# A change to a kernel

A Trainium2 kernel in raw Bass. Each change is traced through the code before it is run; then its result is given, and at the end why.

## The inputs

The reference program's inputs, by name, type and shape:

~~~text
x: float32 [1, 1024, 128]
ctx_1024: float32 [1, 6404, 128]
g_xattn: float32 [1]
g_ffn: float32 [1]
L0_xattn_Wq: float32 [128, 128]
L0_xattn_Wkv: float32 [16, 128]
L0_xattn_Wc: float32 [128, 128]
L0_ffn_rW1: float32 [128, 512]
L0_ffn_rb1: float32 [512]
L0_ffn_rW2: float32 [512, 512]
L0_ffn_rb2: float32 [512]
L0_ffn_rW3: float32 [512, 8]
L0_ffn_rb3: float32 [8]
L0_ffn_eW1: float32 [8, 128, 512]
L0_ffn_eb1: float32 [8, 512]
L0_ffn_eW2: float32 [8, 512, 128]
L0_ffn_eb2: float32 [8, 128]
~~~

## The kernel

This version passes the check below. Parts that the changes do not touch are left out, as marked.

~~~python
from contextlib import ExitStack
import concourse.bass as bass
from concourse import mybir
F32 = mybir.dt.float32
F32R = mybir.dt.float32r
BF16 = mybir.dt.bfloat16
U32 = mybir.dt.uint32
ALU = mybir.AluOpType
ACT = mybir.ActivationFunctionType
AX = mybir.AxisListType
P = 128
D = 128
TOK = 1024
NT = TOK // P
M = 6404
PAIRS = M // 2
NKV = -(-PAIRS // P)
TAIL = PAIRS - (NKV - 1) * P
H, DH = 16, 8
HALF = 512
NL = TOK // HALF
SCALE = 1.0 / (DH ** 0.5)
EPS = 1e-5
HID = 4 * D
KH = HID // P
E, TOPK = 8, 2
CAP = int(TOK / E * 1.25)
SLOTS = E * CAP
NS = SLOTS // P
NG, GH = 4, 4
RS = 32
W = 256
NQ = TOK // W
TQ = W // P
HB = HALF // W
NCH = 8
CH_ENDS = [2 * -(-PAIRS * (c + 1) // (2 * NCH)) for c in range(NCH)]
CHUNKS = [(0 if c == 0 else CH_ENDS[c - 1], CH_ENDS[c]) for c in range(NCH)]
CHUNK = max(e - b for b, e in CHUNKS)
MID = CHUNKS[NCH // 2][0]
NKG = -(-PAIRS // HALF)
LOWEST = -3.0e38
LEAD = 5
FAR = 16384.0
def program(nc, x, ctx_mem, g_xattn, g_ffn, Wq, Wkv, Wc, rW1, rb1, rW2, rb2, rW3, rb3, eW1, eb1, eW2, eb2, out):
    kv = ctx_mem.rearrange("a m d -> (a m) d")
    kv_pairs = ctx_mem.rearrange("a (r two) d -> (a r) (two d)", two=2)
    xf = x.rearrange("a l d -> (a l) d")
    outf = out.rearrange("a l d -> (a l) d")
    with ExitStack() as stack:
        def sb(name, shape, dt=F32):
            return stack.enter_context(nc.sbuf_tensor(name, shape, dt))
        def sem(name):
            return stack.enter_context(nc.semaphore(name))
        ps = stack.enter_context(nc.psum_tensor("ps", [P, 8 * HALF], F32))
        def bank(b, n=1):
            return ps[:, b * HALF:(b + n) * HALF]
# ... lines 58 to 60 left out
        x_sb = sb("x_sb", [P, NT, D])
        consts = sb("consts", [P, HALF])
        C_WQ, C_WC, C_WKV, C_B, C_ROW = 0, 128, 256, 272, 320
        gates = sb("gates", [P, 2])
        xn = sb("xn", [P, NT, D])
        xnT = sb("xnT", [P, TOK])
        x1 = sb("x1", [P, NT, D])
        stats = sb("stats", [P, NT, 6])
        mv = sb("mv", [P, NT, 2])
        var_eps = sb("var_eps", [P, NT])
        rstd = sb("rstd", [P, NT])
        minus_half = sb("minus_half", [P, NT])
# ... lines 73 to 83 left out
        def sba(name, shape, dt=F32):
            return attention.enter_context(nc.sbuf_tensor(name, shape, dt))
# ... lines 86 to 98 left out
        with ExitStack() as early:
            gain = early.enter_context(nc.sbuf_tensor("gain", [P, 3, CHUNK], F32))
            q_nat = early.enter_context(nc.sbuf_tensor("q_nat", [P, NT, D], F32))
            q_a = early.enter_context(nc.sbuf_tensor("q_a", [P, HALF], F32R))
            pick_p = early.enter_context(nc.sbuf_tensor("pick_p", [P, NT, P], BF16))
            q_x = early.enter_context(nc.sbuf_tensor("q_x", [P, HALF], F32))
        k_blk = sba("k_blk", [P, GH, TOK], F32R)
        q_hi = sba("q_hi", [P, TOK], F32R)
        q_lo = sba("q_lo", [P, TOK], F32R)
# ... lines 108 to 174 left out
        with ExitStack() as hidden:
            h1 = hidden.enter_context(nc.sbuf_tensor("h1", [P, KH, TOK], F32))
            h2 = hidden.enter_context(nc.sbuf_tensor("h2", [P, KH, TOK], F32))
# ... lines 178 to 219 left out
        eo = sb("eo", [P, NS, 2, D], F32R)
        acc = sb("acc", [P, NT, D])
        fin = sb("fin", [P, NT, D])
        s_x = sem("x_loaded"); s_kv = [sem(f"kv_loaded{j}") for j in range(6)]
        s_small = sem("small_loaded"); s_wql = sem("wq_loaded"); s_w = sem("weights_loaded")
        s_const = sem("pool_consts");
        s_cT = sem("consts_transposed"); s_cs = sem("consts_copied")
        s_ve = sem("variance_ready"); s_rstd = sem("rstd_ready"); s_xn = sem("xn_ready")
        s_xT = sem("xn_transposed"); s_xTs = sem("xnT_copied"); s_qp = sem("q_projected")
        s_qhi = sem("q_hi_ready"); s_qlo = sem("q_lo_ready")
# ... lines 230 to 243 left out
        s_dve = sem("dve_step"); s_dveb = sem("dve_attention_step"); s_pool = sem("pool_step")
# ... lines 245 to 254 left out
        s_cmb = sem("combined"); s_acc = sem("rows_added"); s_fin = sem("out_rows_ready"); s_out = sem("out_stored")
        block = stack.enter_context(nc.Block())
        KV_PIECE = 5
        done_with = [[t for t in range(NS) if e * CAP < (t + 1) * P <= (e + 1) * CAP] for e in range(E)]
        groups = [e for e in range(E) if done_with[e]]
        combine_at = lambda i: ((0, 1, 2, 7)[i // 2] * HALF + (i % 2) * 2 * D)
        def turns(c):
            upto = [2 * -(-e // HALF) for _, e in CHUNKS] + [2 * NKG]
            return range(0 if c < 0 else upto[c], upto[c + 1])
        def max_jobs(T):
            units = H // (2 if T <= 4 else 1)
            jobs = []
            for i in range(NT):
                jobs += [(i, u) for u in range(units)]
                if i:
                    jobs.insert(len(jobs) - units + 1, (i - 1, None))
            return jobs + [(NT - 1, None)]
        def by_rise(T, m):
            return max_jobs(T)[m][1] is not None and m in jobs_at(T, -1)
        def place_of(T, m):
            return m % (4 if m in jobs_at(T, -1) else 2)
        def rises_before(T, m):
            return sum(by_rise(T, k) for k in range(m))
        def heads_of(T, unit):
            hu = 2 if T <= 4 else 1
            g, j = divmod(unit * hu, GH)
            return g, j, j + hu
        def max_turns(T):
            jobs = max_jobs(T)
            return [jobs.index((TQ * (q + 1) - 1, None)) + 1 for q in range(NQ)]
        def jobs_at(T, step):
            n, steps = len(max_jobs(T)), NQ * NG * T
            def upto(x):
                return min(n, max_turns(T)[0] + LEAD + -(-(x + 1) * n // steps))
            return range(0 if step < 0 else upto(step - 1), upto(step))
        HIDDEN_AT = {0: [(1, 0)], 1: [(1, 1), (1, 2)], 2: [(1, 3)], 4: [(2, 0)], 6: [(2, 1)], 8: [(2, 2)]}
        def by_count(eng, emit):
            with eng.register("rows_" + str(eng.engine).split(".")[-1]) as reg:
                eng.wait_ge(s_count, 1)
                eng.reg_load(reg, n_rows[0:1, 0:1])
                n = eng.snap(reg, min_val=1, max_val=TOK)
                with eng.If(n <= 3 * P):
                    emit(3)
                with eng.Else():
                    with eng.If(n <= 4 * P):
                        emit(4)
                    with eng.Else():
                        emit(NT)
        @block.sync
        def _(sp):
            sp.dma_start(x_sb[:], xf.rearrange("(t p) d -> p t d", p=P)).then_inc(s_x, 16)
            for j in range(5):
                rows = kv_pairs[j * KV_PIECE * P:(j + 1) * KV_PIECE * P, :]
                sp.dma_start(kv_nat[:, j * KV_PIECE:(j + 1) * KV_PIECE].rearrange("p t two d -> p t (two d)"),
                             rows.rearrange("(t p) d -> p t d", p=P)).then_inc(s_kv[j], 16)
            sp.dma_start(kv_nat[0:TAIL, NKV - 1].rearrange("p two d -> p (two d)"),
                         kv_pairs[(NKV - 1) * P:PAIRS, :]).then_inc(s_kv[5], 16)
            sp.dma_start(rw1_sb[:], rW1).then_inc(s_w, 16)
            sp.dma_start(rw2_sb[:], rW2.rearrange("(k p) n -> p k n", p=P)).then_inc(s_w, 16)
            sp.dma_start(rw3_sb[:], rW3.rearrange("(k p) n -> p k n", p=P)).then_inc(s_w, 16)
            sp.dma_start(ew1_sb[:], eW1.rearrange("e c h -> c e h")).then_inc(s_w, 16)
            sp.dma_start(ew2_sb[:], eW2.rearrange("e (k p) c -> p e k c", p=P)).then_inc(s_w, 16)
            def minus_max_rows(T):
                for q, done in enumerate(max_turns(T)):
                    sp.wait_ge(s_p1u, done)
                    cols = slice(q * W, (q + 1) * W)
                    for r, src in ((3 * DH, nm_hi), (3 * DH + 1, nm_lo)):
                        sp.dma_start(q_rows[r:P:RS, :, cols].bitcast(F32), src[:, cols].bitcast(F32)
                                     ).then_inc(s_nmrow[q], 16)
            by_count(sp, minus_max_rows)
            for c in range(NT // 2):
                sp.wait_ge(s_fin, 2 * c + 2)
                sp.dma_start(outf[2 * c * P:2 * (c + 1) * P, :].rearrange("(t p) d -> p t d", p=P),
                             fin[:, 2 * c:2 * c + 2, :]).then_inc(s_out, 16)
            sp.wait_ge(s_out, 16 * NT // 2)
        @block.gpsimd
        def _(pool):
            n = [0]
            def link(ins):
                n[0] += 1
                ins.then_inc(s_pool, 1)
                pool.wait_ge(s_pool, n[0])
            link(pool.memset(ident[:], 0.0))
            pool.affine_select(out=ident[:], in_=ident[:], compare_op=ALU.not_equal, fill=1.0, base=0,
                               pattern=[[-1, P]], channel_multiplier=1).then_inc(s_const, 1)
            link(pool.memset(ones[:], 1.0))
            pool.affine_select(out=below[:], in_=ones[:], compare_op=ALU.is_gt, fill=0.0, base=0,
                               pattern=[[1, P]], channel_multiplier=-1).then_inc(s_const, 1)
            link(pool.memset(minus_half[:], -0.5))
            for j in range(6):
                pool.wait_ge(s_kv[j], 16)
                r, tiles = (P, slice(j * KV_PIECE, (j + 1) * KV_PIECE)) if j < 5 else (TAIL, slice(NKV - 1, NKV))
                pool.tensor_tensor(kv_nat[0:r, tiles, 1, :], kv_nat[0:r, tiles, 1, :], kv_nat[0:r, tiles, 0, :],
                                   ALU.subtract).then_inc(s_kd, 1)
                if j == 0:
                    pool.wait_ge(s_ve, 1)
                    pool.tensor_tensor(rstd[:], var_eps[:], minus_half[:], ALU.pow).then_inc(s_rstd, 1)
            link(pool.iota(iota8_i[:], pattern=[[1, E]], base=0, channel_multiplier=0))
            pool.tensor_copy(iota8[:], iota8_i[:]).then_inc(s_const, 1)
            link(pool.memset(not_earlier[:], 0.0))
            link(pool.affine_select(out=not_earlier[:], in_=not_earlier[:], compare_op=ALU.is_gt, fill=-FAR,
# ... lines 356 to 371 left out
            link(pool.memset(wq_rep[:], 0.0))
            pool.memset(wk_rep[:], 0.0).then_inc(s_const, 1)
            link(pool.memset(all_b[:], 1.0))
            link(pool.tensor_copy(below_b[:], below[:]))
# ... lines 376 to 380 left out
            def low_queries(k):
                g, half = k // NL, k % NL
                pool.wait_ge(s_qa, k + 1)
                pool.tensor_tensor(q_rows[:, g, half * HALF:(half + 1) * HALF], q_x[:], q_a[:].bitcast(F32), ALU.add
                                   ).then_inc(s_q4u, 1)
            def index_of(i):
                link(pool.tensor_copy(at_f[:], at[:, i % 2:i % 2 + 1]))
                pool.wait_ge(s_dot, i + 1)
                link(pool.tensor_scalar(odd[:], dot[:, i % 2:i % 2 + 1], 0.0, None, ALU.is_gt))
                link(pool.tensor_scalar(idxf[:, i:i + 1], at_f[:], 2.0, odd[:, 0:1], ALU.mult, ALU.add))
                if i:
                    pool.wait_ge(s_row, i)
                pool.tensor_scalar(diag[:], ident[:], idxf[:, i:i + 1], None, ALU.mult).then_inc(s_diag, 1)
            def own_row(i):
                pool.wait_ge(s_rowc, i + 1)
                if i:
                    pool.wait_ge(s_hits, i)
                pool.tensor_tensor(own[:], id_row[:, i * P:(i + 1) * P], not_earlier[:], ALU.add).then_inc(s_own, 1)
            def first_of(i):
                pool.wait_ge(s_hits, i + 1)
                link(pool.tensor_tensor(hits_a[:, i:i + 1], hits_a[:, i:i + 1], hits_b[:, i:i + 1], ALU.add))
                link(pool.tensor_scalar(first[:, i:i + 1], hits_a[:, i:i + 1], 0.0, None, ALU.is_equal))
                pool.tensor_tensor(seen_f[:, i + 1:i + 2], seen_f[:, i:i + 1], first[:, i:i + 1], ALU.add
                                   ).then_inc(s_first, 1)
                pool.wait_ge(s_first, i + 1)
            for i in range(NT):
# ... lines 407 to 423 left out
                    break
                pool.wait_ge(s_pair[b2], 16 * (i // 2 + 1))
                link(pool.tensor_tensor(pair[:, b2, D:], pair[:, b2, D:], pair[:, b2, 0:D], ALU.subtract))
                pool.wait_ge(s_qn, NL)
                pool.tensor_tensor(pair[:, b2, 0:D], pair[:, b2, D:], q_nat[:, i, :], ALU.mult).then_inc(s_dots, 1)
            first_of(NT - 2)
            def gather(T):
                pool.wait_ge(s_idxc, 1)
                for t in range(T):
                    if t >= 4:
                        pool.wait_ge(s_mT, t - 3)
                    pool.indirect_dma_start(out=mem[:, t, :], out_offset=None, in_=kv,
                                            in_offset=bass.IndirectOffsetOnAxis(ap=row_u[:, t:t + 1], axis=0)
                                            ).then_inc(s_mem[t % 4], 16)
                    if t == 2:
                        pool.memset(k_blk[:].bitcast(F32)[:, :, 0:T * P], 0.0).then_inc(s_kz, 1)
            by_count(pool, gather)
            for half in range(NL):
                pool.wait_ge(s_ve, half + 2)
                t = slice(4 * half, 4 * half + 4)
                pool.tensor_tensor(rstd[:, t], var_eps[:, t], minus_half[:, t], ALU.pow).then_inc(s_rstd, 1)
            pool.wait_ge(s_x1, NT)
            link(pool.iota(tok1_i8[:], pattern=[[P, NT]], base=1, channel_multiplier=1))
# ... lines 447 to 456 left out
            pool.sem_inc(s_tok, 1)
            pool.wait_ge(s_xh, NL)
            pool.tensor_tensor(xn_lo[:], xn[:], xn_hi[:], ALU.subtract).then_inc(s_xl, 1)
            link(pool.iota(tok1_i[:], pattern=[[1, TOK]], base=1, channel_multiplier=0))
            pool.tensor_copy(tok1_row[:], tok1_i[:]).then_inc(s_tok, 1)
        @block.scalar
        def _(act):
# ... lines 464 to 473 left out
            act.wait_ge(s_cT, 1)
            act.copy(consts[:, 0:D], ps[:, 3 * HALF:3 * HALF + D]).then_inc(s_cs, 1)
            def round_kv(jobs):
                for k in jobs:
                    g, part = divmod(k, 2)
                    act.wait_ge(s_kvT, k + 1)
                    cols = slice(g * HALF, min((g + 1) * HALF, PAIRS))
                    act.copy(kvt_hi[part][:, cols], ps[:, (6 + part) * HALF:(6 + part) * HALF + cols.stop - cols.start]
                             ).then_inc(s_khi, 1)
            round_kv(turns(-1))
            for n in range(NL):
                act.wait_ge(s_xT, n + 1)
                act.copy(xnT[:, n * HALF:(n + 1) * HALF], bank(4 + n)).then_inc(s_xTs, 1)
            for n in range(NL):
                act.wait_ge(s_qp, n + 1)
                act.copy(q_hi[:, n * HALF:(n + 1) * HALF], bank(4 + n)).then_inc(s_qhi, 1)
            round_kv(turns(0))
            for n in range(NL):
                act.wait_ge(s_qnp, n + 1)
                act.copy(q_nat[:, 4 * n:4 * n + 4, :], bank(4 + n).rearrange("p (t e) -> p t e", t=4)).then_inc(s_qn, 1)
            def index_row(i):
                act.wait_ge(s_row, i + 1)
                act.copy(id_row[:, i * P:(i + 1) * P], ps[:, 6 * HALF:6 * HALF + P]).then_inc(s_rowc, 1)
            def side_jobs(i):
                if i >= 2:
                    index_row(i - 2)
                act.wait_ge(s_q4, i)
                if i >= 2:
                    act.wait_ge(s_q4u, i - 1)
                act.activation(q_x[:], bank(7), ACT.Identity, scale=q_low[:, 0:1])
                act.activation(q_a[:], bank(7), ACT.Identity, scale=q_sgn[:, 0:1]).then_inc(s_qa, 1)
            for i in range(NT):
                for c, (start, end) in enumerate(CHUNKS):
# ... lines 507 to 513 left out
                    act.activation(gain[:, m % 3, 0:end - start], ps[:, b:b + end - start], ACT.Relu).then_inc(s_rl, 1)
                    if c == 2 and i >= 1:
                        side_jobs(i)
                if i == 0:
                    act.wait_ge(s_cT, 2)
                    act.copy(consts[:, D:C_ROW + 10], ps[:, 7 * HALF + D:7 * HALF + C_ROW + 10]).then_inc(s_cs, 1)
                    act.wait_ge(s_cs, 2)
                    act.activation(gates[:], consts[:, C_ROW + E:C_ROW + E + 2], ACT.Tanh).then_inc(s_cs, 1)
                    act.wait_ge(s_const, 4)
                    act.copy(wk_rep[:, :, 0:3 * DH].rearrange("p j (r d) -> p j r d", r=3),
                             consts[:, C_WKV:C_WKV + DH].unsqueeze(1).unsqueeze(1).broadcast_to([P, GH, 3, DH])
                             ).then_inc(s_cs, 1)
                    act.copy(wq_rep[:, :, 0:3 * DH].rearrange("p h (r d) -> p h r d", r=3),
                             consts[:, C_WQ:C_WQ + D].rearrange("p (h d) -> p h d", h=H).unsqueeze(2)
                             .broadcast_to([P, H, 3, DH])).then_inc(s_cs, 1)
            side_jobs(NT)
            index_row(NT - 1)
            def hidden_rows(layer, half, k):
                src, done, to, c = ((s_h1, s_h1s, h1, C_B + E * KH) if layer == 1 else
                                    (s_h2, s_h2s, h2, C_B + E * KH + KH))
                n = KH * half + k
                act.wait_ge(src, n + 1)
                act.activation(to[:, k, half * HALF:(half + 1) * HALF], bank(n % 4), ACT.Relu,
                               bias=consts[:, c + k:c + k + 1]).then_inc(done, 1)
            def attention_act(T):
                for t in range(T + 1):
                    if t < T:
                        act.wait_ge(s_mT, t + 1)
                        act.copy(memT[:, t * P:(t + 1) * P], ps[:, (t % 2) * HALF:(t % 2) * HALF + P]).then_inc(s_mTs, 1)
                    if t:
                        act.wait_ge(s_mkv, t)
# ... lines 545 to 553 left out
                def rise_of(m):
                    if by_rise(T, m):
                        act.wait_ge(s_p1d, rises_before(T, m) + 1)
                        w = (2 if T <= 4 else 1) * T * P // 2
                        b = (2 * place_of(T, m) + 1) * HALF
                        act.activation(rise[:, place_of(T, m), 0:w], ps[:, b:b + w], ACT.Relu).then_inc(s_p1r, 1)
                for m in jobs_at(T, -1):
                    rise_of(m)
                def copy_av(group):
                    q, g = divmod(group, NG)
                    act.wait_ge(s_avd, (group + 1) * T)
                    if q >= 2:
                        act.wait_ge(s_avT, TQ * (q - 1))
                    act.copy(av[:, q % 2, g, :], ps[:, 6 * HALF:6 * HALF + W]).then_inc(s_avc, 1)
# ... lines 568 to 619 left out
            for e in range(E + 2):
                for k in (range(KH) if e < E else ()):
# ... lines 622 to 625 left out
                    act.activation(hh[:, e % 2, k, :], ps[:, b * HALF:b * HALF + CAP], ACT.Relu,
                                   bias=consts[:, C_B + KH * e + k:C_B + KH * e + k + 1]).then_inc(s_e1s, 1)
                if e >= 2 and e - 2 in groups:
                    act.wait_ge(s_iw, 1)
# ... lines 630 to 634 left out
        def _(dve):
            n = [0]
            def link(ins):
                n[0] += 1
                ins.then_inc(s_dve, 1)
                dve.wait_ge(s_dve, n[0])
            def normalise(src, tiles, phase):
                dve.wait_ge(s_rstd, phase)
                for i in tiles:
                    dve.tensor_scalar(xn[:, i, :], src[:, i, :], mv[:, i, 0:1], rstd[:, i:i + 1],
                                      ALU.subtract, ALU.mult).then_inc(s_xn, 1)
            link(dve.memset(best[:], LOWEST))
            dve.wait_ge(s_x, 16)
            dve.wait_ge(s_const, 1)
            for i in range(NT):
                n[0] += 1
                dve.bn_stats(stats[:, i, :], x_sb[:, i, :]).then_inc(s_dve, 1)
            dve.wait_ge(s_dve, n[0])
            for i in range(NT):
                n[0] += 1
                dve.bn_aggr(mv[:, i, :], stats[:, i, :]).then_inc(s_dve, 1)
            dve.wait_ge(s_dve, n[0])
            dve.tensor_scalar(var_eps[:], mv[:, :, 1], EPS, None, ALU.add).then_inc(s_ve, 1)
            normalise(x_sb, range(NT), 1)
            def kvt_lows(jobs):
                for k in jobs:
                    g, part = divmod(k, 2)
                    dve.wait_ge(s_khi, k + 1)
                    cols = slice(g * HALF, min((g + 1) * HALF, PAIRS))
                    dve.tensor_tensor(kvt_lo[part][:, cols], ps[:, (6 + part) * HALF:(6 + part) * HALF + cols.stop - cols.start],
                                      kvt_hi[part][:, cols], ALU.subtract).then_inc(s_klo, 1)
            kvt_lows(turns(-1))
            for h in range(NL):
                dve.wait_ge(s_qhi, h + 1)
                dve.tensor_tensor(q_lo[:, h * HALF:(h + 1) * HALF], bank(4 + h), q_hi[:, h * HALF:(h + 1) * HALF],
                                  ALU.subtract).then_inc(s_qlo, 1)
            def dot_of(i):
                dve.wait_ge(s_dots, i + 1)
                dve.tensor_reduce(dot[:, i % 2:i % 2 + 1], pair[:, i % 2, 0:D], AX.X, ALU.add).then_inc(s_dot, 1)
            def hits_of(i):
                if i:
                    dve.wait_ge(s_diag, i + 1)
                    dve.wait_ge(s_rowc, i)
                    dve.wait_ge(s_hits, i)
                    dve.tensor_scalar(junk[:, P:P + i * P], id_row[:, 0:i * P], idxf[:, i:i + 1], 0.0, ALU.is_equal,
                                      ALU.add, accum_out=hits_a[:, i:i + 1])
                dve.wait_ge(s_own, i + 1)
                dve.tensor_scalar(junk[:, 0:P], own[:], idxf[:, i:i + 1], 0.0, ALU.is_equal, ALU.add,
                                  accum_out=hits_b[:, i:i + 1]).then_inc(s_hits, 1)
            kvt_lows(turns(0))
            for i in range(NT):
                b2 = i % 2
                for c, (start, end) in enumerate(CHUNKS):
# ... lines 688 to 705 left out
                    if c == NCH - 1:
                        n[0] += 1
                        dve.tensor_tensor(later[:], best8[:, b2, 1, 0:1], best8[:, b2, 0, 0:1], ALU.is_gt).then_inc(s_dve, 1)
                        dve.wait_ge(s_idx, 2 * i + 2)
                        link(dve.scalar_tensor_tensor(out=apart[:], in0=at8[:, b2, 1, 0:1], scalar=float(MID),
                                                      in1=at8[:, b2, 0, 0:1], op0=ALU.add, op1=ALU.subtract))
                        dve.scalar_tensor_tensor(out=at[:, b2:b2 + 1], in0=apart[:], scalar=later[:, 0:1],
                                                 in1=at8[:, b2, 0, 0:1], op0=ALU.mult, op1=ALU.add).then_inc(s_at, 1)
                    if c == 5 and i >= 1:
                        dot_of(i - 1)
                    if c == 6 and i >= 2:
                        hits_of(i - 2)
# ... lines 718 to 727 left out
            dve.wait_ge(s_row, i)
            dve.tensor_scalar(diag[:], ident[:], idxf[:, i:i + 1], None, ALU.mult).then_inc(s_diag, 1)
            link(dve.tensor_scalar(junk[:, P:P + i * P], id_row[:, 0:i * P], idxf[:, i:i + 1], 0.0, ALU.is_equal,
                                   ALU.add, accum_out=hits_a[:, i:i + 1]))
# ... lines 732 to 767 left out
            def attention_dve(T):
                n = [0]
                def link(ins):
                    n[0] += 1
                    ins.then_inc(s_dveb, 1)
                    dve.wait_ge(s_dveb, n[0])
# ... lines 774 to 806 left out
                def max_job(m):
                    i, unit = jobs[m]
                    dve.wait_ge(s_p1, m + 1)
                    if unit is not None and by_rise(T, m):
                        dve.wait_ge(s_p1r, rises_before(T, m) + 1)
                        g, j0, j1 = heads_of(T, unit)
                        for j in range(j0, j1):
                            b, k = 2 * place_of(T, m) * HALF + (j - j0) * hk, slice((j - j0) * hk, (j - j0 + 1) * hk)
                            last = dve.tensor_tensor_reduce(out=rise[:, place_of(T, m), k], in0=ps[:, b:b + hk],
                                                            in1=rise[:, place_of(T, m), k], scale=1.0, scalar=LOWEST,
                                                            op0=ALU.add, op1=ALU.max,
                                                            accum_out=mx[:, i, NG * j + g:NG * j + g + 1])
                        last.then_inc(s_p1u, 1)
                    elif unit is not None:
                        g, j0, j1 = heads_of(T, unit)
                        if hu == 2:
                            sc = bank(2 * place_of(T, m), 2).rearrange("p (h k) -> p h k", h=2)[:, :, 0:T * P]
                            to = mx[:, i, :].rearrange("p (j g) -> p j g", j=GH)[:, j0:j1, g]
                        else:
                            sc, to = bank(2 * place_of(T, m), 2), mx[:, i, NG * j0 + g:NG * j0 + g + 1]
                        dve.tensor_reduce(to, sc, AX.X, ALU.max).then_inc(s_p1u, 1)
                    else:
                        c = slice(i * P, (i + 1) * P)
                        mt = ps[0:H, 2 * place_of(T, m) * HALF:2 * place_of(T, m) * HALF + P]
                        link(dve.tensor_scalar(nm_hi[:, c], mt, -1.0, None, ALU.mult))
                        dve.scalar_tensor_tensor(out=nm_lo[:, c], in0=mt, scalar=-1.0, in1=nm_hi[:, c].bitcast(F32),
                                                 op0=ALU.mult, op1=ALU.subtract).then_inc(s_p1u, 1)
                for m in jobs_at(T, -1):
                    max_job(m)
                for period in range(1, NQ + 2):
                    for s in range(steps):
                        if period >= 2 and s >= 2 and s % 2 == 0 and (s - 2) // 4 < TQ:
# ... lines 839 to 846 left out
                            else:
# ... lines 848 to 854 left out
                                if i % 4 == 3:
                                    t = slice(i - 3, i + 1)
                                    dve.tensor_scalar(var_eps[:, t], mv[:, t, 1], EPS, None, ALU.add).then_inc(s_ve, 1)
                        if period == NQ and s == 1:
                            normalise(x1, range(4), 2)
                        for m in (jobs_at(T, (period - 1) * steps + s) if period <= NQ else ()):
                            max_job(m)
            by_count(dve, attention_dve)
            normalise(x1, range(4, NT), 3)
            for half in range(NL):
                t = slice(4 * half, 4 * half + 4)
                dve.wait_ge(s_r, 4 * half + 4)
# ... lines 867 to 869 left out
                for i in range(4 * half, 4 * half + 4):
                    n[0] += 1
                    dve.max(m8[:, i, :], r8[:, i, :]).then_inc(s_dve, 1)
                dve.wait_ge(s_dve, n[0])
                dve.tensor_tensor(below_top[:, t, :], m8[:, t, :], m8[:, t, 0:1].broadcast_to([P, 4, 8]), ALU.subtract
                                  ).then_inc(s_m8, 1)
                for i in range(4 * half, 4 * half + 4):
                    n[0] += 1
                    dve.max_index(i8[:, i, :], m8[:, i, :], r8[:, i, :]).then_inc(s_dve, 1)
            dve.wait_ge(s_dve, n[0])
            link(dve.tensor_copy(i8f[:], i8[:, :, 0:TOPK].rearrange("p t k -> p k t")))
            for k in range(TOPK):
# ... lines 882 to 975 left out
            def out_rows(c):
                t, b = slice(2 * c, 2 * c + 2), combine_at(2 * c)
                low = ps[:, b:b + HALF].rearrange("p (t k d) -> p t k d", t=2, k=2)[:, :, 1, :]
                dve.wait_ge(s_acc, c + 1)
                dve.tensor_tensor(fin[:, t, :], low, acc[:, t, :], ALU.add).then_inc(s_fin, 2)
            for c in range(NT // 2):
                t, b = slice(2 * c, 2 * c + 2), combine_at(2 * c)
                high = ps[:, b:b + HALF].rearrange("p (t k d) -> p t k d", t=2, k=2)[:, :, 0, :]
                dve.wait_ge(s_cmb, c + 1)
                dve.tensor_tensor(acc[:, t, :], high, x1[:, t, :], ALU.add).then_inc(s_acc, 1)
                if c:
                    out_rows(c - 1)
            out_rows(NT // 2 - 1)
        @block.tensor
        def _(pe):
            b5, b7 = 5 * HALF, 7 * HALF
            pe.wait_ge(s_const, 1)
            pe.wait_ge(s_wql, 16)
            pe.transpose(ps[:, 3 * HALF + C_WQ:3 * HALF + C_WQ + D], wq_nat[:], ident[:]).then_inc(s_cT, 1)
            def turn_kv(jobs):
                for k in jobs:
                    g, part = divmod(k, 2)
                    if k >= 2:
                        pe.wait_ge(s_klo, k - 1)
                    for t in range(4 * g, min(4 * g + 4, NKV)):
                        pe.wait_ge(s_kd, t // KV_PIECE + 1)
                        r = P if t < NKV - 1 else TAIL
                        col = (6 + part) * HALF + (t - 4 * g) * P
                        last = pe.transpose(ps[:, col:col + r], kv_nat[0:r, t, part, :], ident[0:r, 0:r])
                    last.then_inc(s_kvT, 1)
            turn_kv(turns(-1))
            for half in range(NL):
                pe.wait_ge(s_xn, 4 * (half + 1))
                for t in range(4):
                    last = pe.transpose(ps[:, (4 + half) * HALF + t * P:(4 + half) * HALF + (t + 1) * P],
                                        xn[:, 4 * half + t, :], ident[:])
                last.then_inc(s_xT, 1)
            pe.wait_ge(s_cs, 1)
            for half in range(NL):
                pe.wait_ge(s_xTs, half + 1)
                pe.matmul(bank(4 + half), consts[:, C_WQ:C_WQ + D], xnT[:, half * HALF:(half + 1) * HALF],
                          start=True, stop=True).then_inc(s_qp, 1)
            turn_kv(turns(0))
            for half in range(NL):
                pe.wait_ge(s_qlo, half + 1)
                for t in range(4):
                    last = pe.matmul(ps[:, (4 + half) * HALF + t * P:(4 + half) * HALF + (t + 1) * P],
                                     xnT[:, half * HALF + t * P:half * HALF + (t + 1) * P], consts[:, C_WQ:C_WQ + D],
                                     start=True, stop=True)
                last.then_inc(s_qnp, 1)
            def small_operands():
                pe.wait_ge(s_const, 2)
                pe.wait_ge(s_small, 16 * 9)
                pe.wait_ge(s_klo, 2 * NKG)
                pe.transpose(ps[:, b7 + C_WC:b7 + C_WC + D], wc_nat[:], ident[:])
                pe.transpose(ps[:, b7 + C_WKV:b7 + C_WKV + 2 * DH], wkv_nat[:], ident[0:2 * DH, 0:2 * DH])
                nb = E * KH + 2 * KH + E
                pe.transpose(ps[:, b7 + C_B:b7 + C_B + nb], bias_nat[:], ident[0:nb, 0:nb])
                pe.matmul(ps[:, b7 + C_ROW:b7 + C_ROW + 10], ones[0:1, :], row10[:], start=True, stop=True
                          ).then_inc(s_cT, 1)
            def index_row(i):
                pe.wait_ge(s_diag, i + 1)
                if i:
                    pe.wait_ge(s_rowc, i)
                pe.matmul(ps[:, 6 * HALF:6 * HALF + P], ones[:], diag[:], start=True, stop=True).then_inc(s_row, 1)
            def side_jobs(i):
                if i >= 2:
                    index_row(i - 2)
                g, half = (i - 1) // NL, (i - 1) % NL
                pe.wait_ge(s_cs, 5)
                if i >= 2:
                    pe.wait_ge(s_qa, i - 1)
                pe.matmul(bank(7), wq_rep[:, GH * g:GH * (g + 1), :].rearrange("p j r -> p (j r)"),
                          xnT[:, half * HALF:(half + 1) * HALF], start=True, stop=True).then_inc(s_q4, 1)
            for i in range(NT):
                q_h, q_l = q_hi[:, i * P:(i + 1) * P], q_lo[:, i * P:(i + 1) * P]
                for c, (start, end) in enumerate(CHUNKS):
                    if i == 0:
                        if c:
                            turn_kv(turns(c))
                        pe.wait_ge(s_klo, turns(c).start)
                    m = i * NCH + c
                    if m == 0:
                        pe.wait_ge(s_qn, NL)
                    if m >= 3:
                        pe.wait_ge(s_scu, m - 2)
                    for part, done in ((1, s_scd), (0, s_sc)):
# ... lines 1063 to 1067 left out
                        pe.matmul(o, q_l, hi, start=False, stop=True).then_inc(done, 1)
                    if c == 2 and i >= 1:
                        side_jobs(i)
                if i == 0:
                    small_operands()
            side_jobs(NT)
            index_row(NT - 1)
            pe.wait_ge(s_first, NT)
# ... lines 1076 to 1099 left out
            def turn_xn(half):
                pe.wait_ge(s_xn, NT + 4 * (half + 1))
                for t in range(4):
                    last = pe.transpose(ps[:, (4 + half) * HALF + t * P:(4 + half) * HALF + (t + 1) * P],
                                        xn[:, 4 * half + t, :], ident[:])
                last.then_inc(s_xT, 1)
# ... lines 1106 to 1133 left out
                def weigh(u):
                    group, t = divmod(u, T)
                    pe.wait_ge(s_ex, (GH // HB) * (u + 1))
                    if t == 0 and group:
                        pe.wait_ge(s_avc, group)
                    for j in range(GH):
                        last = pe.matmul(ps[RS * j:RS * (j + 1), 6 * HALF:6 * HALF + W], v_ext[:, t, :],
                                         probs[:, u % 2, j, :], start=(t == 0), stop=(t == T - 1),
                                         skip_group_check=True)
                    last.then_inc(s_avd, 1)
                def max_job(m):
                    i, unit = jobs[m]
                    opening = len(jobs_at(T, -1))
                    if m < opening:
                        if m >= 4:
                            pe.wait_ge(s_p1u, m - 3)
                    else:
                        pe.wait_ge(s_p1u, max(opening, m - 1))
                    if unit is None:
                        pe.wait_ge(s_p1u, m if m == len(jobs) - 1 else m - 1)
                        pe.transpose(ps[0:H, 2 * place_of(T, m) * HALF:2 * place_of(T, m) * HALF + P], mx[:, i, :], ident[:]
                                     ).then_inc(s_p1, 1)
                        return
                    g, j0, j1 = heads_of(T, unit)
                    if by_rise(T, m):
                        for b, keys, done in ((2 * place_of(T, m) + 1, kd_blk, s_p1d), (2 * place_of(T, m), k_blk, s_p1)):
                            o = ps[:, b * HALF:b * HALF + hu * hk].rearrange("p (j k) -> p j k", j=hu)
                            pe.matmul(o, q_rows[:, g, i * P:(i + 1) * P], keys[:, j0:j1, 0:hk], start=True, stop=True
                                      ).then_inc(done, 1)
                        return
                    for j in range(j0, j1):
                        for c in range(0, T * P, HALF):
                            w = min(HALF, T * P - c)
                            b = 2 * place_of(T, m) + j - j0 + c // HALF
                            last = pe.matmul(ps[:, b * HALF:b * HALF + w], q_rows[:, g, i * P:(i + 1) * P],
                                             k_blk[:, j, c:c + w], start=True, stop=True)
                    last.then_inc(s_p1, 1)
# ... lines 1171 to 1231 left out
            def router_products(tiles):
                for i in tiles:
                    pe.wait_ge(s_h2s, KH * (i // 4 + 1))
                    for c in range(KH):
                        o = (6 + i // 4) * HALF + (i % 4) * E
                        last = pe.matmul(ps[:, o:o + E], h2[:, c, i * P:(i + 1) * P],
                                         rw3_sb[:, c, :], start=(c == 0), stop=(c == KH - 1))
                    last.then_inc(s_r, 1)
# ... lines 1240 to 1317 left out
_INS = ['x', 'ctx_1024', 'g_xattn', 'g_ffn', 'L0_xattn_Wq', 'L0_xattn_Wkv', 'L0_xattn_Wc', 'L0_ffn_rW1', 'L0_ffn_rb1',
        'L0_ffn_rW2', 'L0_ffn_rb2', 'L0_ffn_rW3', 'L0_ffn_rb3', 'L0_ffn_eW1', 'L0_ffn_eb1', 'L0_ffn_eW2', 'L0_ffn_eb2']
def kernel(**inputs):
# ... lines 1321 to 1326 left out
    for name in _INS:
        a = _np.ascontiguousarray(inputs[name])
        arrays[f"in_{name}_dram"] = a
        args.append(nc.dram_tensor(f"in_{name}_dram", a.shape, _mybir.dt.from_np(a.dtype), kind="ExternalInput").ap())
    args.append(nc.dram_tensor("out_0_dram", (1, TOK, D), _mybir.dt.float32, kind="ExternalOutput").ap())
# ... lines 1332 to 1335 left out
~~~

## The check

Each version is built for the chip and then run in the instruction-level simulator with its race detector on. The run must end, and the outputs must be finite and agree with the reference within bounds. A version can fail by a data race, a semaphore race, a deadlock, NaN or inf, wrong values, a read of memory that it has not written, or a refusal by the build. The simulator fills memory that was never written with NaN and refuses most reads of bytes that still belong to an earlier tile.

## Change 1, to the kernel above

~~~diff
--- before.py
+++ after.py
@@ -220,7 +220,7 @@
         eo = sb("eo", [P, NS, 2, D], F32R)
         acc = sb("acc", [P, NT, D])
         fin = sb("fin", [P, NT, D])
-        s_x = sem("x_loaded"); s_kv = [sem(f"kv_loaded{j}") for j in range(6)]
+        s_x = [sem(f"x_loaded{half}") for half in range(NL)]; s_kv = [sem(f"kv_loaded{j}") for j in range(6)]
         s_small = sem("small_loaded"); s_wql = sem("wq_loaded"); s_w = sem("weights_loaded")
         s_const = sem("pool_consts");
         s_cT = sem("consts_transposed"); s_cs = sem("consts_copied")
@@ -255,6 +255,7 @@
         s_cmb = sem("combined"); s_acc = sem("rows_added"); s_fin = sem("out_rows_ready"); s_out = sem("out_stored")
         block = stack.enter_context(nc.Block())
         KV_PIECE = 5
+        q_bank = (4, 6)
         done_with = [[t for t in range(NS) if e * CAP < (t + 1) * P <= (e + 1) * CAP] for e in range(E)]
         groups = [e for e in range(E) if done_with[e]]
         combine_at = lambda i: ((0, 1, 2, 7)[i // 2] * HALF + (i % 2) * 2 * D)
@@ -302,7 +303,9 @@
                         emit(NT)
         @block.sync
         def _(sp):
-            sp.dma_start(x_sb[:], xf.rearrange("(t p) d -> p t d", p=P)).then_inc(s_x, 16)
+            for half in range(NL):
+                sp.dma_start(x_sb[:, 4 * half:4 * half + 4, :],
+                             xf[half * HALF:(half + 1) * HALF, :].rearrange("(t p) d -> p t d", p=P)).then_inc(s_x[half], 16)
             for j in range(5):
                 rows = kv_pairs[j * KV_PIECE * P:(j + 1) * KV_PIECE * P, :]
                 sp.dma_start(kv_nat[:, j * KV_PIECE:(j + 1) * KV_PIECE].rearrange("p t two d -> p t (two d)"),
@@ -341,14 +344,16 @@
             pool.affine_select(out=below[:], in_=ones[:], compare_op=ALU.is_gt, fill=0.0, base=0,
                                pattern=[[1, P]], channel_multiplier=-1).then_inc(s_const, 1)
             link(pool.memset(minus_half[:], -0.5))
+            for half in range(NL):
+                pool.wait_ge(s_ve, half + 1)
+                t = slice(4 * half, 4 * half + 4)
+                pool.tensor_tensor(rstd[:, t], var_eps[:, t], minus_half[:, t], ALU.pow).then_inc(s_rstd, 1)
+            pool.wait_ge(s_xn, NT)
             for j in range(6):
                 pool.wait_ge(s_kv[j], 16)
                 r, tiles = (P, slice(j * KV_PIECE, (j + 1) * KV_PIECE)) if j < 5 else (TAIL, slice(NKV - 1, NKV))
                 pool.tensor_tensor(kv_nat[0:r, tiles, 1, :], kv_nat[0:r, tiles, 1, :], kv_nat[0:r, tiles, 0, :],
                                    ALU.subtract).then_inc(s_kd, 1)
-                if j == 0:
-                    pool.wait_ge(s_ve, 1)
-                    pool.tensor_tensor(rstd[:], var_eps[:], minus_half[:], ALU.pow).then_inc(s_rstd, 1)
             link(pool.iota(iota8_i[:], pattern=[[1, E]], base=0, channel_multiplier=0))
             pool.tensor_copy(iota8[:], iota8_i[:]).then_inc(s_const, 1)
             link(pool.memset(not_earlier[:], 0.0))
@@ -424,7 +429,7 @@
                     break
                 pool.wait_ge(s_pair[b2], 16 * (i // 2 + 1))
                 link(pool.tensor_tensor(pair[:, b2, D:], pair[:, b2, D:], pair[:, b2, 0:D], ALU.subtract))
-                pool.wait_ge(s_qn, NL)
+                pool.wait_ge(s_qn, i // 4 + 1)
                 pool.tensor_tensor(pair[:, b2, 0:D], pair[:, b2, D:], q_nat[:, i, :], ALU.mult).then_inc(s_dots, 1)
             first_of(NT - 2)
             def gather(T):
@@ -439,7 +444,7 @@
                         pool.memset(k_blk[:].bitcast(F32)[:, :, 0:T * P], 0.0).then_inc(s_kz, 1)
             by_count(pool, gather)
             for half in range(NL):
-                pool.wait_ge(s_ve, half + 2)
+                pool.wait_ge(s_ve, NL + half + 1)
                 t = slice(4 * half, 4 * half + 4)
                 pool.tensor_tensor(rstd[:, t], var_eps[:, t], minus_half[:, t], ALU.pow).then_inc(s_rstd, 1)
             pool.wait_ge(s_x1, NT)
@@ -480,17 +485,21 @@
                     cols = slice(g * HALF, min((g + 1) * HALF, PAIRS))
                     act.copy(kvt_hi[part][:, cols], ps[:, (6 + part) * HALF:(6 + part) * HALF + cols.stop - cols.start]
                              ).then_inc(s_khi, 1)
-            round_kv(turns(-1))
-            for n in range(NL):
-                act.wait_ge(s_xT, n + 1)
-                act.copy(xnT[:, n * HALF:(n + 1) * HALF], bank(4 + n)).then_inc(s_xTs, 1)
-            for n in range(NL):
-                act.wait_ge(s_qp, n + 1)
-                act.copy(q_hi[:, n * HALF:(n + 1) * HALF], bank(4 + n)).then_inc(s_qhi, 1)
+            def copy_turned(half):
+                act.wait_ge(s_xT, half + 1)
+                act.copy(xnT[:, half * HALF:(half + 1) * HALF], bank(q_bank[half])).then_inc(s_xTs, 1)
+            def round_q(half):
+                act.wait_ge(s_qp, half + 1)
+                act.copy(q_hi[:, half * HALF:(half + 1) * HALF], bank(q_bank[half])).then_inc(s_qhi, 1)
+            def copy_q_nat(half):
+                act.wait_ge(s_qnp, half + 1)
+                act.copy(q_nat[:, 4 * half:4 * half + 4, :], bank(6).rearrange("p (t e) -> p t e", t=4)).then_inc(s_qn, 1)
+            first_turns = list(turns(-1))
+            round_kv(first_turns[:1])
+            copy_turned(0)
+            round_q(0)
+            round_kv(first_turns[1:])
             round_kv(turns(0))
-            for n in range(NL):
-                act.wait_ge(s_qnp, n + 1)
-                act.copy(q_nat[:, 4 * n:4 * n + 4, :], bank(4 + n).rearrange("p (t e) -> p t e", t=4)).then_inc(s_qn, 1)
             def index_row(i):
                 act.wait_ge(s_row, i + 1)
                 act.copy(id_row[:, i * P:(i + 1) * P], ps[:, 6 * HALF:6 * HALF + P]).then_inc(s_rowc, 1)
@@ -514,7 +523,14 @@
                     act.activation(gain[:, m % 3, 0:end - start], ps[:, b:b + end - start], ACT.Relu).then_inc(s_rl, 1)
                     if c == 2 and i >= 1:
                         side_jobs(i)
+                    if i == 1 and c == 1:
+                        copy_turned(1)
+                    if i == 1 and c == 4:
+                        round_q(1)
+                    if i == 1 and c == 7:
+                        copy_q_nat(1)
                 if i == 0:
+                    copy_q_nat(0)
                     act.wait_ge(s_cT, 2)
                     act.copy(consts[:, D:C_ROW + 10], ps[:, 7 * HALF + D:7 * HALF + C_ROW + 10]).then_inc(s_cs, 1)
                     act.wait_ge(s_cs, 2)
@@ -644,18 +660,20 @@
                     dve.tensor_scalar(xn[:, i, :], src[:, i, :], mv[:, i, 0:1], rstd[:, i:i + 1],
                                       ALU.subtract, ALU.mult).then_inc(s_xn, 1)
             link(dve.memset(best[:], LOWEST))
-            dve.wait_ge(s_x, 16)
-            dve.wait_ge(s_const, 1)
-            for i in range(NT):
-                n[0] += 1
-                dve.bn_stats(stats[:, i, :], x_sb[:, i, :]).then_inc(s_dve, 1)
-            dve.wait_ge(s_dve, n[0])
-            for i in range(NT):
-                n[0] += 1
-                dve.bn_aggr(mv[:, i, :], stats[:, i, :]).then_inc(s_dve, 1)
-            dve.wait_ge(s_dve, n[0])
-            dve.tensor_scalar(var_eps[:], mv[:, :, 1], EPS, None, ALU.add).then_inc(s_ve, 1)
-            normalise(x_sb, range(NT), 1)
+            for half in range(NL):
+                dve.wait_ge(s_x[half], 16)
+                for i in range(4 * half, 4 * half + 4):
+                    n[0] += 1
+                    dve.bn_stats(stats[:, i, :], x_sb[:, i, :]).then_inc(s_dve, 1)
+                dve.wait_ge(s_dve, n[0])
+                for i in range(4 * half, 4 * half + 4):
+                    n[0] += 1
+                    dve.bn_aggr(mv[:, i, :], stats[:, i, :]).then_inc(s_dve, 1)
+                dve.wait_ge(s_dve, n[0])
+                t = slice(4 * half, 4 * half + 4)
+                dve.tensor_scalar(var_eps[:, t], mv[:, t, 1], EPS, None, ALU.add).then_inc(s_ve, 1)
+            for half in range(NL):
+                normalise(x_sb, range(4 * half, 4 * half + 4), half + 1)
             def kvt_lows(jobs):
                 for k in jobs:
                     g, part = divmod(k, 2)
@@ -663,11 +681,14 @@
                     cols = slice(g * HALF, min((g + 1) * HALF, PAIRS))
                     dve.tensor_tensor(kvt_lo[part][:, cols], ps[:, (6 + part) * HALF:(6 + part) * HALF + cols.stop - cols.start],
                                       kvt_hi[part][:, cols], ALU.subtract).then_inc(s_klo, 1)
-            kvt_lows(turns(-1))
-            for h in range(NL):
-                dve.wait_ge(s_qhi, h + 1)
-                dve.tensor_tensor(q_lo[:, h * HALF:(h + 1) * HALF], bank(4 + h), q_hi[:, h * HALF:(h + 1) * HALF],
-                                  ALU.subtract).then_inc(s_qlo, 1)
+            def low_q(half):
+                dve.wait_ge(s_qhi, half + 1)
+                cols = slice(half * HALF, (half + 1) * HALF)
+                dve.tensor_tensor(q_lo[:, cols], bank(q_bank[half]), q_hi[:, cols], ALU.subtract).then_inc(s_qlo, 1)
+            first_turns = list(turns(-1))
+            kvt_lows(first_turns[:1])
+            low_q(0)
+            kvt_lows(first_turns[1:])
             def dot_of(i):
                 dve.wait_ge(s_dots, i + 1)
                 dve.tensor_reduce(dot[:, i % 2:i % 2 + 1], pair[:, i % 2, 0:D], AX.X, ALU.add).then_inc(s_dot, 1)
@@ -711,6 +732,8 @@
                                                       in1=at8[:, b2, 0, 0:1], op0=ALU.add, op1=ALU.subtract))
                         dve.scalar_tensor_tensor(out=at[:, b2:b2 + 1], in0=apart[:], scalar=later[:, 0:1],
                                                  in1=at8[:, b2, 0, 0:1], op0=ALU.mult, op1=ALU.add).then_inc(s_at, 1)
+                    if i == 1 and c == 4:
+                        low_q(1)
                     if c == 5 and i >= 1:
                         dot_of(i - 1)
                     if c == 6 and i >= 2:
@@ -856,11 +879,11 @@
                                     t = slice(i - 3, i + 1)
                                     dve.tensor_scalar(var_eps[:, t], mv[:, t, 1], EPS, None, ALU.add).then_inc(s_ve, 1)
                         if period == NQ and s == 1:
-                            normalise(x1, range(4), 2)
+                            normalise(x1, range(4), NL + 1)
                         for m in (jobs_at(T, (period - 1) * steps + s) if period <= NQ else ()):
                             max_job(m)
             by_count(dve, attention_dve)
-            normalise(x1, range(4, NT), 3)
+            normalise(x1, range(4, NT), NL + 2)
             for half in range(NL):
                 t = slice(4 * half, 4 * half + 4)
                 dve.wait_ge(s_r, 4 * half + 4)
@@ -1003,26 +1026,30 @@
                         col = (6 + part) * HALF + (t - 4 * g) * P
                         last = pe.transpose(ps[:, col:col + r], kv_nat[0:r, t, part, :], ident[0:r, 0:r])
                     last.then_inc(s_kvT, 1)
-            turn_kv(turns(-1))
-            for half in range(NL):
+            def turn_x(half):
                 pe.wait_ge(s_xn, 4 * (half + 1))
                 for t in range(4):
-                    last = pe.transpose(ps[:, (4 + half) * HALF + t * P:(4 + half) * HALF + (t + 1) * P],
+                    last = pe.transpose(ps[:, q_bank[half] * HALF + t * P:q_bank[half] * HALF + (t + 1) * P],
                                         xn[:, 4 * half + t, :], ident[:])
                 last.then_inc(s_xT, 1)
-            pe.wait_ge(s_cs, 1)
-            for half in range(NL):
+            def project_q(half):
                 pe.wait_ge(s_xTs, half + 1)
-                pe.matmul(bank(4 + half), consts[:, C_WQ:C_WQ + D], xnT[:, half * HALF:(half + 1) * HALF],
+                pe.matmul(bank(q_bank[half]), consts[:, C_WQ:C_WQ + D], xnT[:, half * HALF:(half + 1) * HALF],
                           start=True, stop=True).then_inc(s_qp, 1)
-            turn_kv(turns(0))
-            for half in range(NL):
+            def project_q_nat(half):
                 pe.wait_ge(s_qlo, half + 1)
                 for t in range(4):
-                    last = pe.matmul(ps[:, (4 + half) * HALF + t * P:(4 + half) * HALF + (t + 1) * P],
+                    last = pe.matmul(ps[:, 6 * HALF + t * P:6 * HALF + (t + 1) * P],
                                      xnT[:, half * HALF + t * P:half * HALF + (t + 1) * P], consts[:, C_WQ:C_WQ + D],
                                      start=True, stop=True)
                 last.then_inc(s_qnp, 1)
+            first_turns = list(turns(-1))
+            turn_kv(first_turns[:1])
+            turn_x(0)
+            pe.wait_ge(s_cs, 1)
+            project_q(0)
+            turn_kv(first_turns[1:])
+            turn_kv(turns(0))
             def small_operands():
                 pe.wait_ge(s_const, 2)
                 pe.wait_ge(s_small, 16 * 9)
@@ -1037,6 +1064,8 @@
                 pe.wait_ge(s_diag, i + 1)
                 if i:
                     pe.wait_ge(s_rowc, i)
+                else:
+                    pe.wait_ge(s_qn, NL)
                 pe.matmul(ps[:, 6 * HALF:6 * HALF + P], ones[:], diag[:], start=True, stop=True).then_inc(s_row, 1)
             def side_jobs(i):
                 if i >= 2:
@@ -1056,7 +1085,7 @@
                         pe.wait_ge(s_klo, turns(c).start)
                     m = i * NCH + c
                     if m == 0:
-                        pe.wait_ge(s_qn, NL)
+                        pe.wait_ge(s_qlo, 1)
                     if m >= 3:
                         pe.wait_ge(s_scu, m - 2)
                     for part, done in ((1, s_scd), (0, s_sc)):
@@ -1068,7 +1097,16 @@
                         pe.matmul(o, q_l, hi, start=False, stop=True).then_inc(done, 1)
                     if c == 2 and i >= 1:
                         side_jobs(i)
+                    if i == 1 and c == 0:
+                        pe.wait_ge(s_qn, 1)
+                        turn_x(1)
+                    if i == 1 and c == 3:
+                        project_q(1)
+                    if i == 1 and c == 6:
+                        project_q_nat(1)
                 if i == 0:
+                    pe.wait_ge(s_klo, 2 * NKG)
+                    project_q_nat(0)
                     small_operands()
             side_jobs(NT)
             index_row(NT - 1)
~~~

### Trace

**Step 1. Hunks in order.**
- `s_x` becomes two semaphores, and `q_bank = (4, 6)` is new.
- Sync: x loads in two DMAs of four tiles each.
- Pool: `rstd` is computed in two halves on `s_ve` 1 and 2, then `wait_ge(s_xn, NT)` precedes the kv subtractions. The `q_nat` wait becomes `i // 4 + 1`, and the late `s_ve` waits become `NL + half + 1`.
- ACT: the q copies split. Half 0 runs early from bank 4. Half 1 runs inside i = 1 from bank 6. `q_nat` comes from bank 6.
- DVE: statistics by half, `wait_ge(s_const, 1)` removed, `low_q(0)` early, `low_q(1)` at i=1, c=4, and normalise phases NL+1 and NL+2.
- PE: `turn_x`, `project_q` and `project_q_nat` are split the same way. `index_row(0)` gains `s_qn` NL. The m == 0 wait changes from `s_qn` NL to `s_qlo` 1.

**Step 2. x load and statistics.** Each half has its own semaphore and DVE waits 16 on each, so completions of two DMAs cannot mix. Half 0 writes `stats[:, 0:4]`, and `wait_ge(s_dve, n[0])` stands before `bn_aggr` and again before `var_eps[:, t]`. With the `best` memset, the counts are 1, 5, 9, then 13, 17. `s_dve` moves only through DVE, so each wait is exact.

**Step 3. `s_ve` and `s_rstd` counts.** First phase: `s_ve` reaches 2 and `s_rstd` 2. The pool waits 1 and 2, and `normalise` waits 1 and 2. Second phase: the pool waits 3 and 4, and DVE waits NL+1 = 3 and NL+2 = 4. The old totals of 1+2 became 2+2, and every printed second-phase threshold rose by one. `minus_half` is linked before its first read. The late rewrites of `var_eps` come after DVE has waited for `s_rstd` 2.

**Step 4. Can `pool.wait_ge(s_xn, NT)` hang?** DVE produces all eight `s_xn` needing only x, `s_rstd` 1 and 2, and its own counts. The pool has issued both rstd halves before this wait. No PE or ACT event is in that path, so the wait is met and `s_kd` follows.

**Step 5. Removed `s_const` wait on DVE.** Printed reads of pool constants on DVE: `ident` in the tail `diag`, after `dve.wait_ge(s_row, i)`. PE waits `s_const` 1 before its first transpose, so `s_row` carries that ordering. The early DVE work, up to `normalise`, touches `best`, `x_sb`, `stats`, `mv`, `var_eps`, `rstd` and `xn` only. Reads in omitted lines cannot be judged.

**Step 6. Turn ranges.** `CH_ENDS` = 402, 802, 1202, 1602, 2002, 2402, 2802, 3202. `upto` = 2, 4, 6, 8, 8, 10, 12, 14, 14. Thus `turns(-1)` = 0, 1; `turns(0)` = 2, 3; `turns(6)` = 12, 13; `turns(7)` is empty. Even jobs use bank 6, odd jobs bank 7.

**Step 7. Start order.** PE: k0 (bank 6), `turn_x(0)` (bank 4), `s_cs` 1, `project_q(0)`, k1, k2, k3. ACT: k0, `copy_turned(0)`, `round_q(0)`, k1, then k2 and k3. DVE: low k0, `low_q(0)`, low k1, then `turns(0)`. PE's k2 waits `s_klo` 1 and k3 waits 2. Both come from jobs already turned, so no cycle forms. Bank 4 passes PE, ACT (`s_xTs` 1), PE (`s_qp` 1), ACT (`s_qhi` 1), DVE (`s_qlo` 1).

**Step 8. Is `s_qlo` 1 enough for m == 0?** The score bank expression is in omitted lines. The three-deep rotation (`m - 2`, `gain[:, m % 3]`) with two products per m suggests banks 0 to 5. Bank 4's last reader is `low_q(0)`, and `s_qlo` 1 closes it, with ACT's two reads earlier in the chain. Bank 5 has no q user now. Bank 3's wq copy is behind `s_cs` 1. Tile 0 reads `q_hi` and `q_lo` columns 0:128, both ready. `q_nat` no longer uses 4 or 5.

**Step 9. End of i = 0.** PE waits `s_klo` 14, so ACT and DVE have left banks 6 and 7. `project_q_nat(0)` writes bank 6, and `small_operands` writes bank 7. ACT runs `copy_q_nat(0)` before `wait_ge(s_cT, 2)`, matching PE's order. `s_qn` becomes 1.

**Step 10. Half 1 inside i = 1.** After m=8, PE waits `s_qn` 1 and `turn_x(1)` writes bank 6, with `s_xn` 8. ACT after m=9 copies and raises `s_xTs` to 2. PE after m=11 waits for that and projects (`s_qp` 2). ACT after m=12 rounds (`s_qhi` 2), and DVE in c=4 subtracts (`s_qlo` 2). PE after m=14 waits for it and writes bank 6 (`s_qnp` 2). ACT after m=15 copies (`s_qn` 2). Each change of engine on bank 6 has its semaphore, as the Trainium skill's PSUM page asks in its rule to guard by bank and quadrant.

**Step 11. Cycle in that chain?** PE at m=12 needs `s_scu` 10, meaning DVE through m=9. DVE's stall in m=12 needs ACT after m=12's relu and PE's `project_q(1)` after m=11. PE m=14 needs `s_scu` 12, m=11 on DVE, which precedes the stall. PE then waits `s_qlo` 2, which needs only ACT and DVE at m=12. ACT at m=15 waits `s_qnp` 2, issued after m=14. All dependencies point backwards.

**Step 12. Side jobs.** `side_jobs(1)` at i=1, c=2 reads `xnT` half 0 into bank 7 after `s_cs` 5. `side_jobs(2)` reads half 1, and PE waited `s_xTs` 2 at i=1, c=3. `index_row(0)` first runs in `side_jobs(2)` and now waits `s_qn` 2, which closes bank 6 against `copy_q_nat(1)`. Later rows use `s_rowc`.

**Step 13. Is half 1 early enough?** Tiles i = 4 to 7 read `q_hi` and `q_lo` columns from 512, and PE waited `s_qlo` 2 in i=1. The pool reads `q_nat[:, 0:4]` on `s_qn` 1 and `q_nat[:, 4]` on `s_qn` 2. ACT writes tiles 4 to 7 while the pool may read 0 to 3, so the bytes are disjoint. `dot_of(0)` at i=1, c=5 needs `s_dots` 1, for which `s_qn` 1 was given at the end of i=0.

**Step 14. Overlay.** `k_blk` (16384 bytes) takes the space freed by `early`: 4824 + 4096 + 2048 + 2048 + 2048 = 15064 bytes. So `q_hi` and `q_lo`, now written while `gain` and `q_nat` are live, lie beyond them if allocation is sequential. The pool clears `k_blk` only in `gather`, long after its own `s_qn` 2 wait. SBUF does not grow, and semaphores grow by one.

**Step 15. Weighing.** No fault stands in the printed lines. The riskiest new access is bank 6's reuse by `turn_x(1)` through `project_q_nat(1)` and then `index_row(0)`. It is closed by `pe.wait_ge(s_qn, 1)` and the new `pe.wait_ge(s_qn, NL)`. The remaining risk lies in the omitted score lines and any omitted DVE read that leaned on `s_const`. The forecast is a pass.

Verdict before the run: it passes the check (chance of passing: 87 in 100).

### Result

The version passed the check. It also gave the right result on a Trainium2 chip.

## Why change 1 passed

A near version failed with a semaphore race:

~~~text
SemaphoreRace: DVE (I-2627) waits for semaphore $100 x_loaded >= 16, which can be met by SP (I-52) (incremented it to 16) and also by SP (I-53) (incremented it to 32): on hardware the wait may pass after either.
~~~

From that version to this one:

~~~diff
--- before.py
+++ after.py
@@ -221,5 +221,5 @@
         acc = sb("acc", [P, NT, D])
         fin = sb("fin", [P, NT, D])
-        s_x = sem("x_loaded"); s_kv = [sem(f"kv_loaded{j}") for j in range(6)]
+        s_x = [sem(f"x_loaded{half}") for half in range(NL)]; s_kv = [sem(f"kv_loaded{j}") for j in range(6)]
         s_small = sem("small_loaded"); s_wql = sem("wq_loaded"); s_w = sem("weights_loaded")
         s_const = sem("pool_consts");
@@ -306,5 +306,5 @@
             for half in range(NL):
                 sp.dma_start(x_sb[:, 4 * half:4 * half + 4, :],
-                             xf[half * HALF:(half + 1) * HALF, :].rearrange("(t p) d -> p t d", p=P)).then_inc(s_x, 16)
+                             xf[half * HALF:(half + 1) * HALF, :].rearrange("(t p) d -> p t d", p=P)).then_inc(s_x[half], 16)
             for j in range(5):
                 rows = kv_pairs[j * KV_PIECE * P:(j + 1) * KV_PIECE * P, :]
@@ -662,5 +662,5 @@
             link(dve.memset(best[:], LOWEST))
             for half in range(NL):
-                dve.wait_ge(s_x, 16 * (half + 1))
+                dve.wait_ge(s_x[half], 16)
                 for i in range(4 * half, 4 * half + 4):
                     n[0] += 1
~~~

The easiest place to break was the split x load. Two SP DMAs now fill `x_sb`, and DVE starts its statistics after the first. The near version let both add 16 to one `s_x`, and DVE waited for `16 * (half + 1)`. The message says the wait for `x_loaded >= 16` can be met by I-52 or by I-53. Issuing both from SP does not order their completions.

The rule behind the message is in the Trainium skill's page "DMA: Bandwidth & Descriptors": a DMA's 16 is the sum of separate engine completions, so two DMAs in flight on one semaphore can fill each other's count. `bn_stats` on tiles 0 to 3 could then read rows that have not landed.

The passing version gives each half its own semaphore: `.then_inc(s_x[half], 16)` against `dve.wait_ge(s_x[half], 16)`. Only one DMA can meet each wait.

The other delicate change is bank 6. `turn_x(1)` enters it after `pe.wait_ge(s_qn, 1)`, and the projection, rounding, subtraction and `q_nat` steps pass it on through `s_xTs`, `s_qp`, `s_qhi`, `s_qlo` and `s_qnp`. `index_row(0)` takes it after `pe.wait_ge(s_qn, NL)`. Variants without those waits were not run.

The trace in hindsight. Step 2 closed the near version's fault: each half has its own semaphore. Steps 9 to 12 closed bank 6. Recounted and right: `s_dve` 1, 5, 9, 13, 17; `s_ve` and `s_rstd` 2+2; the turn ranges; 15064 bytes against 16384. Step 15 put the main risk on bank 6 and did not return to the x load, though step 2 had it. Step 8's banks 0 to 5 for the scores were a guess from the rotation, and step 5 could not see left-out DVE reads. The pass shows no fault there in the simulator, and the chip's right result is one separate observation. Step 11 also rests on left-out `s_scu` increments.

To carry over. When one DMA load is split so that a consumer can start on the first part, check that each part has its own semaphore, or that the only wait is for the full total, or that the later part's increments are ordered after the wait or after the increments that the wait counts; otherwise a threshold of 16 on a shared one does not name the first DMA.
